# A change to a kernel

A Trainium2 kernel in raw Bass. Each change is traced through the code before it is run; then its result is given, and at the end why.

## The inputs

The reference program's inputs, by name, type and shape:

~~~text
x: float32 [6250, 256]
src: int32 [106250]
dst: int32 [106250]
edge_attr_2: float32 [106250, 2]
L0_gnn_W_forward: float32 [64, 256]
L0_gnn_W_reverse: float32 [64, 256]
L0_gnn_attn_forward: float32 [1, 4, 64]
L0_ffn_W_gat: float32 [256, 16]
L0_ffn_att_src: float32 [4, 4]
L0_ffn_att_dst: float32 [4, 4]
L0_ffn_b_gat: float32 [16]
L0_ffn_ln_gamma: float32 [16]
L0_ffn_ln_beta: float32 [16]
L0_ffn_W1: float32 [4, 256, 512]
L0_ffn_b1: float32 [4, 512]
L0_ffn_W2: float32 [4, 512, 256]
L0_ffn_b2: float32 [4, 256]
L0_ffn_edge_index: int32 [2, 131072]
L1_gnn_W: float32 [256, 256]
L1_gnn_b: float32 [256]
L1_gnn_bn_w: float32 [256]
L1_gnn_bn_b: float32 [256]
L1_ffn_router_w1: float32 [256, 128]
L1_ffn_router_b1: float32 [128]
L1_ffn_router_w2: float32 [128, 6]
L1_ffn_router_b2: float32 [6]
L1_ffn_expert_w1: float32 [6, 256, 256]
L1_ffn_expert_b1: float32 [6, 256]
L1_ffn_expert_w2: float32 [6, 256, 256]
L1_ffn_expert_b2: float32 [6, 256]
L1_ffn_expert_w3: float32 [6, 256, 256]
L1_ffn_expert_b3: float32 [6, 256]
~~~

## The kernel

This version passes the check below. Parts that the changes do not touch are left out, as marked.

~~~python
# ... lines 1 to 3 stand in the diff
F32 = mybir.dt.float32
I32 = mybir.dt.int32
ALU = mybir.AluOpType
ACT = mybir.ActivationFunctionType
AX = mybir.AxisListType
RED = bass.bass_isa.ReduceOp
P = 128
N = 6250
D = 256
KD = D // P
NB = 50
VB = N // P
VR = N - VB * P
T = 8
GE = P * T
E1 = 106250
G1 = 104
E2 = 131072 + N
G2 = 136
H = 4
OF = 64
MC = OF + H
AC = H * OF + H
W = 2 * P
EX0 = 4
HB = NB // 2
SC = EX0 * H + H
F0 = 512
M0 = F0 // P
# ... lines 33 to 38 stand in the diff
    def __call__(self, ins):
        self.mark(ins)
        self.eng.wait_ge(self.sem, self.base + self.n)
    def mark(self, ins):
        ins.then_inc(self.sem, 1)
        self.n += 1
# ... lines 45 to 58 stand in the diff
        st = m.sb("st", [P, NB, 6])
        t0 = m.sb("t0", [P, NB])
        t1 = m.sb("t1", [P, NB])
        stats_in = m.sem("stats_in")
        step = m.sem("step")
        var_ready = m.sem("var_ready")
        std_ready = m.sem("std_ready")
        block = stack.enter_context(nc.Block())
        @block.vector
        def _(dve):
            with dve.Fori(0, NB) as n:
                nc.vector.bn_stats(st[:, at(n), :], X[:, at(n), :]).then_inc(stats_in, 1)
# ... lines 71 to 76 left out
            nc.vector.tensor_scalar(t0[:, :], t0[:, :], 1.0 / D, LN_EPS, ALU.mult, ALU.add).then_inc(var_ready, 1)
# ... lines 78 to 82 left out
        def _(act):
            act.wait_ge(var_ready, 1)
            nc.scalar.activation(t1[:, :], t0[:, :], ACT.Sqrt).then_inc(std_ready, 1)
def normalize_project(nc, prefix, X, rstd, nmr, ident, wproj, ncol, table, tcol, keep, parts, k0,
                      HT):
    with ExitStack() as stack:
# ... lines 89 to 91 left out
        rows = [m.sb(f"rows{s}", [P, tcol]) for s in range(2)]
# ... lines 93 to 102 left out
        block = stack.enter_context(nc.Block())
# ... lines 104 to 140 left out
        def _(dve):
# ... lines 142 to 144 left out
            with dve.Fori(0, HB) as i:
                for s in range(2):
# ... lines 147 to 155 left out
                    nc.vector.tensor_copy(rows[s][:, :], psO[s][:, 0:tcol]).then_inc(rows_ready, 1)
        @block.sync
        def _(sp):
            for s in range(2):
                sp.sem_inc(stored[s], 16)
            with sp.Fori(0, HB) as i:
                for s in range(2):
                    n = i * 2 + s
                    sp.wait_ge(rows_ready, n + 3)
                    sp.dma_start(table[at(n, P), :], rows[s][:, :]).then_inc(stored[s], 16)
            for s in range(2):
                sp.wait_ge(stored[s], 16 * (HB + 1))
def gates(nc, prefix, S, GT, ex, tri):
    with ExitStack() as stack:
# ... lines 170 to 173 left out
        top = m.sb("top", [P, NB])
        d = m.sb("d", [P, NB, ex])
        step = m.sem("step")
        d_ready = m.sem("d_ready")
        exp_ready = m.sem("exp_ready")
        block = stack.enter_context(nc.Block())
        wide = [P, NB, ex, ex]
        @block.vector
        def _(dve):
# ... lines 183 to 186 left out
            nc.vector.tensor_tensor(d[:, :, :], S[:, :, :], top[:, :].unsqueeze(2).to_broadcast([P, NB, ex]),
                                    ALU.subtract).then_inc(d_ready, 1)
# ... lines 189 to 196 left out
            link(nc.vector.tensor_reduce(top[:, :], GT[:, :, :], AX.X, ALU.add))
            link(nc.vector.reciprocal(top[:, :], top[:, :]))
            link(nc.vector.tensor_tensor(GT[:, :, :], GT[:, :, :],
                                         top[:, :].unsqueeze(2).to_broadcast([P, NB, ex]), ALU.mult))
        @block.scalar
# ... lines 202 to 377 stand in the diff
        loaded = m.sem("loaded")
        step = m.sem("step")
        big_ready = m.sem("big_ready")
        all_ready = m.sem("all_ready")
        block = stack.enter_context(nc.Block())
        @block.sync
        def _(sp):
            sp.dma_start(attr[:, :, :], attr_in.rearrange("p (e c) -> p e c", c=2)).then_inc(loaded, 16)
# ... lines 386 to 391 stand in the diff
            nc.vector.tensor_reduce(big[:, 2 * H:], attr[:, :, :].rearrange("p e c -> p c e"), AX.X, ALU.max,
                                    apply_absolute_value=True).then_inc(big_ready, 1)
            dve.wait_ge(all_ready, 1)
            link(nc.vector.tensor_tensor(t0[:, :, :], all_big[:, 0:2 * H].rearrange("p (a h) -> p a h", a=2),
                                         all_big[:, 2 * H:].unsqueeze(2).to_broadcast([P, 2, H]), ALU.mult))
            link(nc.vector.tensor_tensor(shift[:, :], t0[:, 0, :], t0[:, 1, :], ALU.add))
        @block.gpsimd
# ... lines 399 to 416 stand in the diff
            link = Steps(dve, step)
# ... lines 418 to 427 stand in the diff
            for hd in range(H):
                link.mark(nc.vector.tensor_tensor(ACC[:, :, hd * OF:(hd + 1) * OF], ACC[:, :, hd * OF:(hd + 1) * OF],
# ... lines 430 to 443 stand in the diff
        top = m.sb("top", [P, H])
        all_top = m.sb("all_top", [P, H])
        t0 = m.sb("t0", [P, NB, H])
        rows = m.sb("rows", [P, NB, 2 * H])
        step = m.sem("step")
        top_ready = m.sem("top_ready")
        all_ready = m.sem("all_ready")
        rows_ready = m.sem("rows_ready")
        stored = m.sem("stored")
        block = stack.enter_context(nc.Block())
        @block.vector
        def _(dve):
            link = Steps(dve, step)
            nc.vector.tensor_reduce(top[:, :], keep[:, :, 0:H].rearrange("p n c -> p c n"), AX.X,
                                    ALU.max).then_inc(top_ready, 1)
            dve.wait_ge(all_ready, 1)
            link(nc.vector.tensor_tensor(t0[:, :, :], keep[:, :, H:2 * H],
                                         all_top[:, :].unsqueeze(1).to_broadcast([P, NB, H]), ALU.add))
            nc.vector.tensor_copy(rows[:, :, 0:H], keep[:, :, H:2 * H]).then_inc(rows_ready, 1)
# ... lines 463 to 465 left out
        def _(pool):
            pool.wait_ge(top_ready, 1)
            nc.gpsimd.partition_all_reduce(all_top[:, :], top[:, :], P, RED.max).then_inc(all_ready, 1)
        @block.sync
        def _(sp):
            sp.wait_ge(rows_ready, 2)
            sp.dma_start(table_dst.rearrange("(n p) c -> p n c", p=P), rows[:, :, :]).then_inc(stored, 16)
            sp.wait_ge(stored, 16)
def routing_graph(nc, prefix, table_src, table_dst, src_in, dst_in, AGG):
    with ExitStack() as stack:
        m = Mem(nc, stack, prefix)
        V = EX0 * H
        src = m.sb("src", [P, (G2 + 2) * T], I32)
        dst = m.sb("dst", [P, (G2 + 2) * T], I32)
# ... lines 480 to 482 left out
        iotai = m.sb("iotai", [P, W], I32)
        iota = m.sb("iota", [P, W])
        stage = [[m.sb(f"stage{s}{e}", [P, T], I32) for e in range(2)] for s in range(2)]
        rows = [m.sb(f"rows{s}", [P, T, V + H]) for s in range(2)]
        rowd = [m.sb(f"rowd{s}", [P, T, 2 * H]) for s in range(2)]
        hot = [m.sb(f"hot{s}", [P, T, W]) for s in range(2)]
        hoth = m.sb("hoth", [P, T, HB])
        sco = m.sb("sco", [P, T, H])
        sc2 = m.sb("sc2", [P, T, H])
        val = m.sb("val", [P, T, SC])
        wide = [m.sb(f"wide{s}", [P, T, HB, SC]) for s in range(2)]
        zero = m.sb("zero", [P, HB * SC])
        sums = m.ps("sums", [P, 2, 512])
        loaded = m.sem("loaded")
        iota_done = m.sem("iota_done")
        step = m.sem("step")
        staged = m.sem("staged")
        landed = [m.sem(f"landed{s}") for s in range(2)]
        rows_used = m.sem("rows_used")
        gathering = m.sem("gathering")
        scores_ready = m.sem("scores_ready")
        weights_ready = m.sem("weights_ready")
        zero_ready = m.sem("zero_ready")
        wide_ready = m.sem("wide_ready")
        summed = m.sem("summed")
        copied = m.sem("copied")
        block = stack.enter_context(nc.Block())
        @block.sync
        def _(sp):
            sp.dma_start(src[:, :], src_in).then_inc(loaded, 16)
            sp.dma_start(dst[:, :], dst_in).then_inc(loaded, 16)
# ... lines 514 to 545 left out
            def put(s, at_columns):
                for k, of in enumerate((src, dst)):
                    nc.vector.tensor_scalar(stage[s][k][:, :], of[:, at_columns], N - 1, 0,
                                            ALU.min, ALU.max).then_inc(staged, 1)
# ... lines 550 to 593 left out
        def _(act):
            def group(n, peeled):
                act.wait_ge(scores_ready, n + 1)
                if not peeled:
                    act.wait_ge(wide_ready, n)
                nc.scalar.activation(val[:, :, V:], sc2[:, :, :], ACT.Exp).then_inc(weights_ready, 1)
            group(0, True)
            with act.Fori(1, G2) as n:
                group(n, False)
# ... lines 603 to 621 left out
def routing_scores(nc, prefix, AGG, b_gat, gamma, beta, S):
    with ExitStack() as stack:
        m = Mem(nc, stack, prefix)
        V = EX0 * H
# ... lines 626 to 628 left out
        rec = m.sb("rec", [P, NB, H])
        t0 = m.sb("t0", [P, NB])
        t1 = m.sb("t1", [P, NB])
        step = m.sem("step")
        var_ready = m.sem("var_ready")
        std_ready = m.sem("std_ready")
        block = stack.enter_context(nc.Block())
# ... lines 636 to 659 left out
        def _(act):
            act.wait_ge(var_ready, 1)
            nc.scalar.activation(t1[:, :], t0[:, :], ACT.Sqrt).then_inc(std_ready, 1)
def experts(nc, prefix, X, HT, GT, ex, sizes, weights, biases, out_bias, funcs, out_dram):
    with ExitStack() as stack:
        m = Mem(nc, stack, prefix)
        L = len(sizes)
# ... lines 667 to 671 left out
        order = [(l, e - l) for e in range(ex + L) for l in reversed(range(L + 1)) if 0 <= e - l < ex]
# ... lines 673 to 683 left out
        block = stack.enter_context(nc.Block())
# ... lines 685 to 748 left out
            def _(sp):
                with sp.Fori(0, VB // 2) as i:
                    sp.wait_ge(y_added, i * (2 * ex) + (2 * ex + 4))
                    sp.dma_start(out_dram[at(i, W), :].rearrange("(b p) d -> p b d", p=P),
                                 X[:, at(i, 2), :]).then_inc(stored, 16)
                sp.wait_ge(y_added, (VB // 2 + 1) * (2 * ex) + 4)
                sp.dma_start(out_dram[VB * P:N, :], X[0:VR, VB, :]).then_inc(stored, 16)
                sp.wait_ge(stored, 16 * (VB // 2 + 1))
# ... lines 757 to 760 left out
        top = m.sb("top", [P, NB])
# ... lines 762 to 767 left out
        step = m.sem("step")
        d_ready = m.sem("d_ready")
        exp_ready = m.sem("exp_ready")
        block = stack.enter_context(nc.Block())
# ... lines 772 to 794 left out
        def _(act):
            act.sem_inc(hid_ready, 2)
            def pair(n, s):
                act.wait_ge(made, n + 1)
                act.wait_ge(logits_ready, n + 1)
                nc.scalar.activation(hid[s][:, :], psH[s][:, :], ACT.Relu, bias=b1[:, 0:1]).then_inc(hid_ready, 1)
            groups(act, pair)
            act.wait_ge(d_ready, 1)
            nc.scalar.activation(LG[:, :, :], LG[:, :, :], ACT.Exp).then_inc(exp_ready, 1)
# ... lines 804 to 827 left out
        block = stack.enter_context(nc.Block())
        @block.scalar
        def _(act):
            with act.Fori(0, NB) as n:
                nc.scalar.activation(ACC[:, at(n), :], X[:, at(n), :], ACT.Identity, bias=nmr[:, at(n)],
                                     scale=rstd[:, at(n)]).then_inc(ready, 1)
        @block.sync
        def _(sp):
            with sp.Fori(0, HB) as i:
                sp.wait_ge(ready, i * 2 + 2)
                sp.dma_start(table[at(i, W), :].rearrange("(b p) d -> p b d", p=P),
                             ACC[:, at(i, 2), :]).then_inc(stored, 16)
            sp.wait_ge(stored, 16 * HB)
# ... lines 841 to 843 left out
        rows = [m.sb(f"rows{s}", [P, D]) for s in range(2)]
# ... lines 845 to 858 left out
        step = m.sem("step")
# ... lines 860 to 864 left out
        added = m.sem("added")
        block = stack.enter_context(nc.Block())
# ... lines 867 to 958 left out
        loaded = m.sem("loaded")
        block = stack.enter_context(nc.Block())
        @block.sync
        def _(sp):
            for to, of in pairs:
                sp.dma_start(to, of).then_inc(loaded, 16)
            sp.wait_ge(loaded, 16 * len(pairs))
def constants(nc, prefix, ident, ACC, tri, ex):
    with ExitStack() as stack:
# ... lines 968 to 971 left out
        block = stack.enter_context(nc.Block())
        @block.gpsimd
        def _(pool):
            nc.gpsimd.memset(ident[:, :], 0.0).then_inc(zeroed, 1)
            pool.wait_ge(zeroed, 1)
            nc.gpsimd.affine_select(out=ident[:, :], in_=ident[:, :], compare_op=ALU.not_equal, fill=1.0,
                                    base=0, pattern=[[-1, P]], channel_multiplier=1).then_inc(ident_done, 1)
        @block.vector
        def _(dve):
            nc.vector.memset(ACC[:, :, :], 0.0)
            nc.vector.memset(tri[:, :, :], 0.0).then_inc(tri_zeroed, 1)
            dve.wait_ge(tri_zeroed, 1)
            for i in range(1, ex):
                nc.vector.memset(tri[:, i, 0:i], 1.0)
def score_columns(nc, prefix, wf, attn, wproj, wgat, att, wg):
    with ExitStack() as stack:
        m = Mem(nc, stack, prefix)
        V = EX0 * H
        prod = m.sb("prod", [P, KD, 2, V])
        psA = m.ps("psA", [P, 2, KD, H])
        made = m.sem("made")
        step = m.sem("step")
        block = stack.enter_context(nc.Block())
        @block.tensor
        def _(pe):
            for a in range(2):
                for k in range(KD):
                    last = nc.tensor.matmul(psA[:, a, k, :], wf[:, a, k * P:(k + 1) * P], attn[:, :],
                                            start=True, stop=True)
            last.then_inc(made, 1)
        @block.vector
        def _(dve):
# ... lines 1004 to 1007 left out
            dve.wait_ge(step, 2)
# ... lines 1009 to 1015 left out
def gnn_ffn(nc, x_in, src1, dst1, first1, attr, w_msg, w_rows, attn_t, w_gat, att, b_gat, gamma, beta,
            e0_w1, e0_b1, e0_w2, e0_b2, src2, dst2, w_gin, b_gin, bn_w, bn_b, r_w1, r_b1, r_w2, r_b2,
            e1_w1, e1_b1, e1_w2, e1_b2, e1_w3, e1_b3, out):
    V = EX0 * H
    t_msg = nc.dram_tensor("t_msg", [NB * P, 2 * MC], F32).ap()
    t_src = nc.dram_tensor("t_src", [NB * P, V + H], F32).ap()
    t_dst = nc.dram_tensor("t_dst", [NB * P, 2 * H], F32).ap()
    t_row = nc.dram_tensor("t_row", [NB * P, D], F32).ap()
    with ExitStack() as whole:
        g = Mem(nc, whole, "all")
        X = g.sb("X", [P, NB, D])
        rstd = g.sb("rstd", [P, NB])
        nmr = g.sb("nmr", [P, NB])
# ... lines 1029 to 1034 stand in the diff
            wproj = a.sb("wproj", [P, KD, 2 * MC])
# ... lines 1036 to 1047 stand in the diff
                    (wgat[:, :, :], w_gat), (att_b[:, :, :], att.partition_broadcast(P)),
                ])
# ... lines 1050 to 1058 stand in the diff
            S = a.sb("S", [P, NB, EX0])
            GT = a.sb("GT", [P, NB, EX0])
            layernorm_stats(nc, "ln1", X, rstd, nmr)
            with ExitStack() as part:
                q = Mem(nc, part, "rout")
                keep = q.sb("keep", [P, NB, 2 * H])
# ... lines 1065 to 1077 left out
            load(nc, "load2", [(w1[:, :, :, :], e0_w1), (w2[:, :, :, :], e0_w2), (b1[:, :, :], e0_b1),
                               (b2[:, :, :], e0_b2.partition_broadcast(P))])
            experts(nc, "ex0", X, HT, GT, EX0, [M0], [w1, w2], [b1], b2, [ACT.Gelu], None)
        with ExitStack() as layer:
            a = Mem(nc, layer, "l1g")
# ... lines 1083 to 1089 stand in the diff
            load(nc, "load3", [(wgin[:, :, :], w_gin)] + [
                (vec[k][:, :], v) for k, v in enumerate((b_gin, bn_w, bn_b))])
            batch_normalized(nc, "bn", X, ACC, HT, ident, wgin, *vec)
        with ExitStack() as layer:
            a = Mem(nc, layer, "l1f")
            HT = a.sb("HT", [P, KD, NB * P])
# ... lines 1096 to 1116 left out
def transpose_normalized(nc, prefix, X, rstd, nmr, ident, HT):
    with ExitStack() as stack:
# ... lines 1119 to 1124 left out
        block = stack.enter_context(nc.Block())
        @block.scalar
        def _(act):
            with act.Fori(0, HB) as i:
                for s in range(2):
                    n = i * 2 + s
                    act.wait_ge(h_turned, n + 1)
                    nc.scalar.activation(h[s][:, :], X[:, at(n), :], ACT.Identity, bias=nmr[:, at(n)],
                                         scale=rstd[:, at(n)]).then_inc(h_ready, 1)
# ... lines 1134 to 1145 left out
        def _(dve):
            dve.sem_inc(HT_ready, 2)
            with dve.Fori(0, HB) as i:
                for s in range(2):
                    n = i * 2 + s
                    dve.wait_ge(h_turned, n + 3)
                    nc.vector.tensor_copy(HT[:, :, at(n, P)], psT[s][:, :, :]).then_inc(HT_ready, 1)
# ... lines 1153 to 1166 left out
    src, dst = i["src"], i["dst"]
    wf, wr = i["L0_gnn_W_forward"], i["L0_gnn_W_reverse"]
    gap = np.zeros((D, H), wf.dtype)
# ... lines 1170 to 1204 left out
~~~

## The check

Each version is built for the chip and then run in the instruction-level simulator with its race detector on. The run must end, and the outputs must be finite and agree with the reference within bounds. A version can fail by a data race, a semaphore race, a deadlock, NaN or inf, wrong values, a read of memory that it has not written, or a refusal by the build. The simulator fills memory that was never written with NaN and refuses most reads of bytes that still belong to an earlier tile. The race detector takes semaphore waits and drains, with what follows from them, as order. Queue order serves between TensorE's matmuls and transposes, except in the row-tile case below; on another engine it does not order a compute instruction's write after an earlier compute instruction's read, whatever the distance. It also counts as data races, when nothing orders them, two engines on one PSUM bank and 32-partition quadrant, reads included; two matmuls from different row tiles of one tiling mode into one bank and quadrant; and two Pool instructions in which different Q7 cores both read or both write the same 16 partitions, the cores being counted from each operand's start partition. A wait on an engine's compute instruction covers its earlier compute instructions. Most reads of SBUF or PSUM bytes last written under another tensor's name are refused, padding included.

## Change 1, to the kernel above

~~~diff
--- before.py
+++ after.py
@@ -1,3 +1,4 @@
+import collections
 import concourse.bass as bass
 from concourse import mybir
 from contextlib import ExitStack
@@ -33,6 +34,7 @@
 EX1 = 6
 LN_EPS = 1e-5
 NEG = -3.0e38
+FAR = 40.0
 class Steps:
     def __init__(self, eng, sem, base=0):
         self.eng, self.sem, self.base, self.n = eng, sem, base, 0
@@ -45,14 +47,24 @@
 def at(i, k=1):
     return bass.ds(i * k, k)
 class Mem:
+    order = {}
     def __init__(self, nc, stack, prefix):
         self.nc, self.stack, self.prefix = nc, stack, prefix
+        self.sems, self.nums = [], []
+        self.waiting = Mem.order.setdefault(id(nc), collections.deque(nc.free_semaphores))
+        stack.callback(self.free_sems)
+    def free_sems(self):
+        if self.sems:
+            self.nc.clear_and_free_semaphores(self.sems)
+            self.waiting.extend(self.nums)
     def sb(self, name, shape, dt=F32):
         return self.stack.enter_context(self.nc.sbuf_tensor(f"{self.prefix}_{name}", shape, dt))
     def ps(self, name, shape):
         return self.stack.enter_context(self.nc.psum_tensor(f"{self.prefix}_{name}", shape, F32))
     def sem(self, name):
-        return self.stack.enter_context(self.nc.semaphore(f"{self.prefix}_{name}"))
+        self.nums.append(self.waiting.popleft())
+        self.sems.append(self.nc.alloc_semaphore(f"{self.prefix}_{name}", self.nums[-1]))
+        return self.sems[-1]
 def layernorm_stats(nc, prefix, X, rstd, nmr):
     with ExitStack() as stack:
         m = Mem(nc, stack, prefix)
@@ -202,176 +214,335 @@
         def _(act):
             act.wait_ge(d_ready, 1)
             nc.scalar.activation(d[:, :, :], d[:, :, :], ACT.Exp).then_inc(exp_ready, 1)
-def sorted_graph(nc, prefix, table, row, src_in, dst_in, first_in, body_columns, ACC, weigh):
-    with ExitStack() as stack:
-        m = Mem(nc, stack, prefix)
-        C = body_columns
-        src = m.sb("src", [P, (G1 + 2) * T], I32)
+def wait(eng, sem, n):
+    if not (isinstance(n, int) and n <= 0):
+        eng.wait_ge(sem, n)
+def when(eng, flag, body):
+    if flag is None:
+        body()
+    else:
+        set_ = eng.value_load(flag[0:1, 0:1], min_val=0, max_val=1)
+        with eng.If(set_ > 0):
+            body()
+def pairs(eng, count, body):
+    for s in range(2):
+        body(s, s)
+    with eng.Fori(1, count // 2) as i:
+        for s in range(2):
+            body(i * 2 + s, s)
+class Graph:
+    def __init__(self, m):
+        self.src = m.sb("src", [P, (G1 + 2) * T], I32)
+        self.rel = m.sb("rel", [P, G1 * T])
+        self.first = m.sb("first", [P, G1])
+        self.base = m.sb("base", [P, G1], I32)
+        self.off = m.sb("off", [P, G1])
+        self.stray = m.sb("stray", [P, 1], I32)
+        self.iota = m.sb("iota", [P, W])
+        self.diff = m.sb("diff", [P, W])
+def read_graph(nc, prefix, gr, src_in, dst_in, first_in):
+    with ExitStack() as stack:
+        m = Mem(nc, stack, prefix)
         dst = m.sb("dst", [P, G1 * T], I32)
-        rel = m.sb("rel", [P, G1 * T])
         first = m.sb("first", [P, G1], I32)
-        base = m.sb("base", [P, G1], I32)
         basef = m.sb("basef", [P, G1])
-        iota = m.sb("iota", [P, W])
         iotai = m.sb("iotai", [P, W], I32)
+        diffi = m.sb("diffi", [P, W], I32)
+        out0 = m.sb("out0", [P, G1 * T])
+        out1 = m.sb("out1", [P, G1 * T])
+        some = m.sb("some", [P, 1])
+        any_ = m.sb("any", [P, 1])
+        loaded = m.sem("loaded")
+        iota_done = m.sem("iota_done")
+        step = m.sem("step")
+        some_ready = m.sem("some_ready")
+        any_ready = m.sem("any_ready")
+        block = stack.enter_context(nc.Block())
+        @block.sync
+        def _(sp):
+            sp.dma_start(dst[:, :], dst_in).then_inc(loaded, 16)
+            sp.dma_start(first[:, :], first_in.partition_broadcast(P)).then_inc(loaded, 16)
+            sp.dma_start(gr.src[:, :], src_in).then_inc(loaded, 16)
+        @block.gpsimd
+        def _(pool):
+            nc.gpsimd.iota(iotai[:, :], pattern=[[1, W]], base=0, channel_multiplier=0).then_inc(iota_done, 1)
+            nc.gpsimd.iota(diffi[:, :], pattern=[[1, W]], base=0, channel_multiplier=-1).then_inc(iota_done, 1)
+            pool.wait_ge(some_ready, 1)
+            nc.gpsimd.partition_all_reduce(any_[:, :], some[:, :], P, RED.max).then_inc(any_ready, 1)
+        @block.vector
+        def _(dve):
+            dve.wait_ge(loaded, 48)
+            dve.wait_ge(iota_done, 2)
+            link = Steps(dve, step)
+            link.mark(nc.vector.tensor_copy(gr.iota[:, :], iotai[:, :]))
+            link.mark(nc.vector.tensor_copy(gr.diff[:, :], diffi[:, :]))
+            link.mark(nc.vector.tensor_copy(gr.first[:, :], first[:, :]))
+            link(nc.vector.tensor_single_scalar(gr.base[:, :], first[:, :], 7, ALU.arith_shift_right))
+            link(nc.vector.tensor_scalar(gr.base[:, :], gr.base[:, :], VB, 0, ALU.min, ALU.max))
+            link(nc.vector.tensor_scalar(basef[:, :], gr.base[:, :], float(P), None, ALU.mult))
+            link(nc.vector.tensor_tensor(gr.off[:, :], gr.first[:, :], basef[:, :], ALU.subtract))
+            link(nc.vector.tensor_tensor(gr.rel[:, :].rearrange("p (g t) -> p g t", t=T),
+                                         dst[:, :].rearrange("p (g t) -> p g t", t=T),
+                                         gr.first[:, :].unsqueeze(2).to_broadcast([P, G1, T]), ALU.subtract))
+            link(nc.vector.tensor_scalar(out0[:, :], gr.rel[:, :], 0.0, None, ALU.is_lt))
+            link(nc.vector.scalar_tensor_tensor(out1[:, :], gr.rel[:, :], float(P), out0[:, :], ALU.is_ge, ALU.add))
+            link(nc.vector.scalar_tensor_tensor(out0[:, :], dst[:, :], 0.0, out1[:, :], ALU.is_ge, ALU.mult))
+            nc.vector.tensor_reduce(some[:, :], out0[:, :], AX.X, ALU.max).then_inc(some_ready, 1)
+            dve.wait_ge(any_ready, 1)
+            link(nc.vector.tensor_copy(gr.stray[:, :], any_[:, :]))
+class Weigh:
+    def __init__(self, attr, shift, smax):
+        self.attr, self.shift, self.smax = attr, shift, smax
+def sorted_graph(nc, prefix, table, row, gr, C, ACC, weigh, flag=None):
+    with ExitStack() as stack:
+        m = Mem(nc, stack, prefix)
         stage = [m.sb(f"stage{s}", [P, T], I32) for s in range(2)]
         rows = [m.sb(f"rows{s}", [P, T, row]) for s in range(2)]
-        hot = [m.sb(f"hot{s}", [P, T, W]) for s in range(2)]
-        sums = [m.ps(f"sums{s}", [P, 2, 512]) for s in range(2)]
+        hot = [m.sb(f"hot{s}", [P, T, P]) for s in range(2)]
+        move = [m.sb(f"move{s}", [P, W]) for s in range(2)]
+        wsum = [m.sb(f"wsum{s}", [P, C]) for s in range(2)]
+        psW = [m.ps(f"psW{s}", [P, 512]) for s in range(2)]
+        psB = [m.ps(f"psB{s}", [P, 2, 512]) for s in range(2)]
         if weigh:
-            attr_in, shift, smax = weigh
-            attr = m.sb("attr", [P, G1 * T, 2])
             val = [m.sb(f"val{s}", [P, T, C]) for s in range(2)]
             prod = m.sb("prod", [P, T, 2, MC])
             msg = m.sb("msg", [P, T, MC])
             sco = m.sb("sco", [P, T, H])
         else:
             val = rows
-        loaded = m.sem("loaded")
-        iota_done = m.sem("iota_done")
         step = m.sem("step")
         src_staged = m.sem("src_staged")
+        gathering = m.sem("gathering")
         landed = [m.sem(f"landed{s}") for s in range(2)]
         rows_used = m.sem("rows_used")
-        gathering = m.sem("gathering")
         hot_ready = m.sem("hot_ready")
+        move_ready = m.sem("move_ready")
         scores_ready = m.sem("scores_ready")
         weights_ready = m.sem("weights_ready")
         val_ready = m.sem("val_ready")
         summed = m.sem("summed")
+        wsum_ready = m.sem("wsum_ready")
+        moved = m.sem("moved")
         added = m.sem("added")
         block = stack.enter_context(nc.Block())
-        @block.sync
-        def _(sp):
-            sp.dma_start(src[:, :], src_in).then_inc(loaded, 16)
-            sp.dma_start(dst[:, :], dst_in).then_inc(loaded, 16)
-            sp.dma_start(first[:, :], first_in.partition_broadcast(P)).then_inc(loaded, 16)
-            if weigh:
-                sp.dma_start(attr[:, :, :], attr_in.rearrange("p (e c) -> p e c", c=2)).then_inc(loaded, 16)
         @block.gpsimd
         def _(pool):
-            nc.gpsimd.iota(iotai[:, :], pattern=[[1, W]], base=0, channel_multiplier=0).then_inc(iota_done, 1)
-            def gather(i, s, peeled):
-                n = i * 2 + s
+            def gather(n, s):
                 pool.wait_ge(src_staged, n + 1)
-                if not peeled:
-                    pool.wait_ge(rows_used if weigh else summed, n - 1)
+                wait(pool, rows_used if weigh else summed, n - 1)
                 pool.sem_inc(gathering, 1)
                 for t in range(T):
                     pool.indirect_dma_start(
                         out=rows[s][:, t, :], out_offset=None, in_=table,
                         in_offset=bass.IndirectOffsetOnAxis(ap=stage[s][:, t:t + 1], axis=0),
                     ).then_inc(landed[s], 16)
-            for s in range(2):
-                gather(0, s, True)
-            with pool.Fori(1, G1 // 2) as i:
-                for s in range(2):
-                    gather(i, s, False)
-        @block.vector
-        def _(dve):
-            dve.wait_ge(loaded, 64 if weigh else 48)
-            dve.wait_ge(iota_done, 1)
-            link = Steps(dve, step)
-            link(nc.vector.tensor_single_scalar(base[:, :], first[:, :], 7, ALU.arith_shift_right))
-            link(nc.vector.tensor_scalar(base[:, :], base[:, :], VB, 0, ALU.min, ALU.max))
-            link(nc.vector.tensor_scalar(basef[:, :], base[:, :], float(P), None, ALU.mult))
-            link(nc.vector.tensor_tensor(rel[:, :].rearrange("p (g t) -> p g t", t=T),
-                                         dst[:, :].rearrange("p (g t) -> p g t", t=T),
-                                         basef[:, :].unsqueeze(2).to_broadcast([P, G1, T]), ALU.subtract))
-            link(nc.vector.tensor_copy(iota[:, :], iotai[:, :]))
-            if weigh:
-                link(nc.vector.memset(smax[:, :, :], NEG))
-            setup = link.n
-            for s in range(2):
-                nc.vector.tensor_scalar(stage[s][:, :], src[:, s * T:(s + 1) * T], N - 1, 0,
+            when(pool, flag, lambda: pairs(pool, G1, gather))
+        @block.vector
+        def _(dve):
+            def put(n, s):
+                nc.vector.tensor_scalar(stage[s][:, :], gr.src[:, at(n, T)], N - 1, 0,
                                         ALU.min, ALU.max).then_inc(src_staged, 1)
-            LINKS = 3 if weigh else 0
             def add_sums(n, s):
-                b = dve.value_load(base[0:1, at(n)], min_val=0, max_val=VB)
-                dve.wait_ge(summed, n + 1)
-                if not (isinstance(n, int) and n == 0):
-                    dve.wait_ge(added, n)
+                b = dve.value_load(gr.base[0:1, at(n)], min_val=0, max_val=VB)
+                dve.wait_ge(moved, n + 1)
+                wait(dve, added, n)
                 nc.vector.tensor_tensor(ACC[:, bass.ds(b, 2), :], ACC[:, bass.ds(b, 2), :],
-                                        sums[s][:, :, 0:C], ALU.add).then_inc(added, 1)
-            def group(i, s, peeled):
-                n = i * 2 + s
-                link = Steps(dve, step, setup + n * LINKS)
-                if not peeled:
-                    dve.wait_ge(summed, n - 1)
-                nc.vector.tensor_tensor(hot[s][:, :, :], iota[:, :].unsqueeze(1).to_broadcast([P, T, W]),
-                                        rel[:, at(n, T)].unsqueeze(2).to_broadcast([P, T, W]),
+                                        psB[s][:, :, 0:C], ALU.add).then_inc(added, 1)
+            STEPS = 3 if weigh else 0
+            def group(n, s):
+                link = Steps(dve, step, n * STEPS)
+                wait(dve, summed, n - 1)
+                nc.vector.tensor_tensor(hot[s][:, :, :], gr.iota[:, 0:P].unsqueeze(1).to_broadcast([P, T, P]),
+                                        gr.rel[:, at(n, T)].unsqueeze(2).to_broadcast([P, T, P]),
                                         ALU.is_equal).then_inc(hot_ready, 1)
-                dve.wait_ge(landed[s], i * 16 * T + 16 * T)
-                nc.vector.tensor_scalar(stage[s][:, :], src[:, at(n + 2, T)], N - 1, 0,
-                                        ALU.min, ALU.max).then_inc(src_staged, 1)
+                wait(dve, moved, n - 1)
+                nc.vector.tensor_scalar(move[s][:, :], gr.diff[:, :], gr.off[:, at(n)], None,
+                                        ALU.is_equal).then_inc(move_ready, 1)
+                if not (isinstance(n, int) and n < 2):
+                    add_sums(n - 2, s)
+                dve.wait_ge(landed[s], (n - s) * (8 * T) + 16 * T)
+                put(n + 2, s)
                 if weigh:
                     nc.vector.tensor_tensor(prod[:, :, :, :],
                                             rows[s][:, :, :].rearrange("p t (a c) -> p t a c", a=2),
-                                            attr[:, at(n, T), :].unsqueeze(3).to_broadcast([P, T, 2, MC]),
+                                            weigh.attr[:, at(n, T), :].unsqueeze(3).to_broadcast([P, T, 2, MC]),
                                             ALU.mult).then_inc(rows_used, 1)
                     dve.wait_ge(rows_used, n + 1)
+                    wait(dve, val_ready, n)
                     link(nc.vector.tensor_tensor(msg[:, :, :], prod[:, :, 0, :], prod[:, :, 1, :], ALU.add))
                     nsc = msg[:, :, OF:MC]
-                    link.mark(nc.vector.tensor_tensor(smax[:, :, :], smax[:, :, :], nsc, ALU.max))
+                    link.mark(nc.vector.tensor_tensor(weigh.smax[:, :, :], weigh.smax[:, :, :], nsc, ALU.max))
                     link(nc.vector.scalar_tensor_tensor(sco[:, :, :], nsc, 0.2, nsc, ALU.mult, ALU.max))
-                    assert link.n == LINKS
+                    assert link.n == STEPS
                     nc.vector.tensor_tensor(sco[:, :, :], sco[:, :, :],
-                                            shift[:, :].unsqueeze(1).to_broadcast([P, T, H]),
+                                            weigh.shift[:, :].unsqueeze(1).to_broadcast([P, T, H]),
                                             ALU.subtract).then_inc(scores_ready, 1)
-                if not (peeled and s == 0):
-                    add_sums(n - 1, 1 - s)
-                if weigh:
                     dve.wait_ge(weights_ready, n + 1)
                     for hd in range(H):
                         last = nc.vector.tensor_tensor(
                             val[s][:, :, hd * OF:(hd + 1) * OF], msg[:, :, 0:OF],
                             val[s][:, :, H * OF + hd:H * OF + hd + 1].to_broadcast([P, T, OF]), ALU.mult)
                     last.then_inc(val_ready, 1)
-            for s in range(2):
-                group(0, s, True)
-            with dve.Fori(1, G1 // 2) as i:
-                for s in range(2):
-                    group(i, s, False)
-            add_sums(G1 - 1, 1)
-        if weigh:
-            @block.scalar
-            def _(act):
-                def group(i, s, peeled):
-                    n = i * 2 + s
+            def body():
+                for s in range(2):
+                    put(s, s)
+                pairs(dve, G1, group)
+                for n in (G1 - 2, G1 - 1):
+                    add_sums(n, n % 2)
+            when(dve, flag, body)
+        @block.scalar
+        def _(act):
+            def take_window(n, s):
+                act.wait_ge(summed, n + 1)
+                wait(act, moved, n - 1)
+                nc.scalar.activation(wsum[s][:, :], psW[s][:, 0:C], ACT.Copy).then_inc(wsum_ready, 1)
+            def group(n, s):
+                if weigh:
                     act.wait_ge(scores_ready, n + 1)
-                    if not peeled:
-                        act.wait_ge(summed, n - 1)
+                    wait(act, summed, n - 1)
                     nc.scalar.activation(val[s][:, :, H * OF:C], sco[:, :, :], ACT.Exp).then_inc(weights_ready, 1)
-                for s in range(2):
-                    group(0, s, True)
-                with act.Fori(1, G1 // 2) as i:
-                    for s in range(2):
-                        group(i, s, False)
+                if not (isinstance(n, int) and n < 1):
+                    take_window(n - 1, 1 - s)
+            def body():
+                pairs(act, G1, group)
+                take_window(G1 - 1, 1)
+            when(act, flag, body)
         @block.tensor
         def _(pe):
-            def group(i, s, peeled):
-                n = i * 2 + s
+            def onto_blocks(n, s):
+                pe.wait_ge(wsum_ready, n + 1)
+                pe.wait_ge(move_ready, n + 1)
+                wait(pe, added, n - 1)
+                for half in range(2):
+                    last = nc.tensor.matmul(psB[s][:, half, 0:C], move[s][:, half * P:(half + 1) * P], wsum[s][:, :],
+                                            start=True, stop=True)
+                last.then_inc(moved, 1)
+            def group(n, s):
                 pe.wait_ge(hot_ready, n + 1)
                 if weigh:
                     pe.wait_ge(val_ready, n + 1)
                 else:
-                    pe.wait_ge(landed[s], i * 16 * T + 16 * T)
-                if not peeled:
-                    pe.wait_ge(added, n - 1)
-                for half in range(2):
+                    pe.wait_ge(landed[s], (n - s) * (8 * T) + 16 * T)
+                wait(pe, wsum_ready, n - 1)
+                for t in range(T):
+                    last = nc.tensor.matmul(psW[s][:, 0:C], hot[s][:, t, :], val[s][:, t, :],
+                                            start=(t == 0), stop=(t == T - 1))
+                last.then_inc(summed, 1)
+                if not (isinstance(n, int) and n < 1):
+                    onto_blocks(n - 1, 1 - s)
+            def body():
+                pairs(pe, G1, group)
+                onto_blocks(G1 - 1, 1)
+            when(pe, flag, body)
+def stray_edges(nc, prefix, table, row, gr, C, ACC, weigh, flag):
+    with ExitStack() as stack:
+        m = Mem(nc, stack, prefix)
+        stage = m.sb("stage", [P, T], I32)
+        rows = m.sb("rows", [P, T, row])
+        hot = m.sb("hot", [P, T, W])
+        d = m.sb("d", [P, T])
+        inside = m.sb("inside", [P, T])
+        node = m.sb("node", [P, T])
+        psB = m.ps("psB", [P, 2, 512])
+        if weigh:
+            val = m.sb("val", [P, T, C])
+            prod = m.sb("prod", [P, T, 2, MC])
+            msg = m.sb("msg", [P, T, MC])
+            sco = m.sb("sco", [P, T, H])
+        else:
+            val = rows
+        step = m.sem("step")
+        staged = m.sem("staged")
+        gathering = m.sem("gathering")
+        landed = m.sem("landed")
+        scores_ready = m.sem("scores_ready")
+        weights_ready = m.sem("weights_ready")
+        hot_ready = m.sem("hot_ready")
+        summed = m.sem("summed")
+        rows_seen = m.sem("rows_seen")
+        block = stack.enter_context(nc.Block())
+        STEPS = 5 + (3 + H if weigh else 0) + HB * 2
+        @block.gpsimd
+        def _(pool):
+            def body():
+                with pool.Fori(0, G1) as g:
+                    pool.wait_ge(staged, g + 1)
+                    pool.sem_inc(gathering, 1)
                     for t in range(T):
-                        last = nc.tensor.matmul(sums[s][:, half, 0:C], hot[s][:, t, half * P:(half + 1) * P],
-                                                val[s][:, t, :], start=(t == 0), stop=(t == T - 1))
-                last.then_inc(summed, 1)
-            for s in range(2):
-                group(0, s, True)
-            with pe.Fori(1, G1 // 2) as i:
-                for s in range(2):
-                    group(i, s, False)
-def attention_bound(nc, prefix, keep, attr_in, shift):
-    with ExitStack() as stack:
-        m = Mem(nc, stack, prefix)
-        attr = m.sb("attr", [P, G1 * T, 2])
+                        pool.indirect_dma_start(
+                            out=rows[:, t, :], out_offset=None, in_=table,
+                            in_offset=bass.IndirectOffsetOnAxis(ap=stage[:, t:t + 1], axis=0),
+                        ).then_inc(landed, 16)
+            when(pool, flag, body)
+        @block.vector
+        def _(dve):
+            def body():
+                with dve.Fori(0, G1) as g:
+                    nc.vector.tensor_scalar(stage[:, :], gr.src[:, at(g, T)], N - 1, 0,
+                                            ALU.min, ALU.max).then_inc(staged, 1)
+                    link = Steps(dve, step, g * STEPS)
+                    rel = gr.rel[:, at(g, T)]
+                    link(nc.vector.tensor_scalar(d[:, :], rel, gr.first[:, at(g)], None, ALU.add))
+                    link(nc.vector.tensor_scalar(inside[:, :], rel, float(P), None, ALU.is_lt))
+                    link(nc.vector.scalar_tensor_tensor(inside[:, :], rel, 0.0, inside[:, :], ALU.is_ge, ALU.mult))
+                    link(nc.vector.scalar_tensor_tensor(inside[:, :], d[:, :], 1.0, inside[:, :], ALU.add, ALU.mult))
+                    link.mark(nc.vector.tensor_tensor(node[:, :], d[:, :], inside[:, :], ALU.subtract))
+                    if weigh:
+                        dve.wait_ge(landed, g * (16 * T) + 16 * T)
+                        link(nc.vector.tensor_tensor(prod[:, :, :, :],
+                                                     rows[:, :, :].rearrange("p t (a c) -> p t a c", a=2),
+                                                     weigh.attr[:, at(g, T), :].unsqueeze(3).to_broadcast([P, T, 2, MC]),
+                                                     ALU.mult))
+                        link(nc.vector.tensor_tensor(msg[:, :, :], prod[:, :, 0, :], prod[:, :, 1, :], ALU.add))
+                        nsc = msg[:, :, OF:MC]
+                        link(nc.vector.scalar_tensor_tensor(sco[:, :, :], nsc, 0.2, nsc, ALU.mult, ALU.max))
+                        nc.vector.tensor_tensor(sco[:, :, :], sco[:, :, :],
+                                                weigh.shift[:, :].unsqueeze(1).to_broadcast([P, T, H]),
+                                                ALU.subtract).then_inc(scores_ready, 1)
+                        dve.wait_ge(weights_ready, g + 1)
+                        for hd in range(H):
+                            link.mark(nc.vector.tensor_tensor(
+                                val[:, :, hd * OF:(hd + 1) * OF], msg[:, :, 0:OF],
+                                val[:, :, H * OF + hd:H * OF + hd + 1].to_broadcast([P, T, OF]), ALU.mult))
+                    fixed = link.n
+                    with dve.Fori(0, HB) as b:
+                        link = Steps(dve, step, g * STEPS + b * 2 + fixed)
+                        dve.wait_ge(step, link.base)
+                        nc.vector.tensor_tensor(hot[:, :, :], gr.iota[:, :].unsqueeze(1).to_broadcast([P, T, W]),
+                                                node[:, :].unsqueeze(2).to_broadcast([P, T, W]),
+                                                ALU.is_equal).then_inc(hot_ready, 1)
+                        dve.wait_ge(hot_ready, g * HB + b + 1)
+                        link.mark(nc.vector.tensor_scalar(node[:, :], node[:, :], float(-W), None, ALU.add))
+                        dve.wait_ge(summed, g * HB + b + 1)
+                        link.mark(nc.vector.tensor_tensor(ACC[:, at(b, 2), :], ACC[:, at(b, 2), :],
+                                                          psB[:, :, 0:C], ALU.add))
+            when(dve, flag, body)
+        if weigh:
+            @block.scalar
+            def _(act):
+                def body():
+                    with act.Fori(0, G1) as g:
+                        act.wait_ge(scores_ready, g + 1)
+                        nc.scalar.activation(val[:, :, H * OF:C], sco[:, :, :], ACT.Exp).then_inc(weights_ready, 1)
+                when(act, flag, body)
+        @block.tensor
+        def _(pe):
+            def body():
+                with pe.Fori(0, G1) as g:
+                    if not weigh:
+                        pe.wait_ge(landed, g * (16 * T) + 16 * T)
+                        pe.sem_inc(rows_seen, 1)
+                    with pe.Fori(0, HB) as b:
+                        pe.wait_ge(hot_ready, g * HB + b + 1)
+                        for half in range(2):
+                            for t in range(T):
+                                last = nc.tensor.matmul(psB[:, half, 0:C], hot[:, t, half * P:(half + 1) * P],
+                                                        val[:, t, :], start=(t == 0), stop=(t == T - 1))
+                        last.then_inc(summed, 1)
+            when(pe, flag, body)
+def attention_bound(nc, prefix, keep, attr_in, attr, shift, smax):
+    with ExitStack() as stack:
+        m = Mem(nc, stack, prefix)
         big = m.sb("big", [P, 2 * H + 2])
         all_big = m.sb("all_big", [P, 2 * H + 2])
         t0 = m.sb("t0", [P, 2, H])
@@ -386,6 +557,7 @@
         @block.vector
         def _(dve):
             link = Steps(dve, step)
+            link(nc.vector.memset(smax[:, :, :], NEG))
             nc.vector.tensor_reduce(big[:, 0:2 * H], keep[:, :, :].rearrange("p n c -> p c n"), AX.X, ALU.max,
                                     apply_absolute_value=True).then_inc(big_ready, 1)
             dve.wait_ge(loaded, 16)
@@ -399,18 +571,16 @@
         def _(pool):
             pool.wait_ge(big_ready, 2)
             nc.gpsimd.partition_all_reduce(all_big[:, :], big[:, :], P, RED.max).then_inc(all_ready, 1)
-def attention_finish(nc, prefix, X, ACC, shift, smax):
+def attention_gap(nc, prefix, gr, shift, smax, gap, again, again_stray):
     with ExitStack() as stack:
         m = Mem(nc, stack, prefix)
         top = m.sb("top", [P, H])
         all_top = m.sb("all_top", [P, H])
-        eps = m.sb("eps", [P, H])
-        rec = m.sb("rec", [P, NB, H])
+        far = m.sb("far", [P, H])
+        most = m.sb("most", [P, 1])
         step = m.sem("step")
         top_ready = m.sem("top_ready")
         all_ready = m.sem("all_ready")
-        gap_ready = m.sem("gap_ready")
-        eps_ready = m.sem("eps_ready")
         block = stack.enter_context(nc.Block())
         @block.vector
         def _(dve):
@@ -418,10 +588,39 @@
             nc.vector.tensor_reduce(top[:, :], smax[:, :, :].rearrange("p t h -> p h t"), AX.X,
                                     ALU.max).then_inc(top_ready, 1)
             dve.wait_ge(all_ready, 1)
-            link(nc.vector.scalar_tensor_tensor(eps[:, :], all_top[:, :], 0.2, all_top[:, :], ALU.mult, ALU.max))
-            nc.vector.tensor_tensor(eps[:, :], eps[:, :], shift[:, :], ALU.subtract).then_inc(gap_ready, 1)
+            link(nc.vector.scalar_tensor_tensor(top[:, :], all_top[:, :], 0.2, all_top[:, :], ALU.mult, ALU.max))
+            link(nc.vector.tensor_tensor(gap[:, :], top[:, :], shift[:, :], ALU.subtract))
+            link(nc.vector.tensor_scalar(far[:, :], gap[:, :], -FAR, None, ALU.is_lt))
+            link(nc.vector.tensor_reduce(most[:, :], far[:, :], AX.X, ALU.max))
+            link(nc.vector.tensor_copy(again[:, :], most[:, :]))
+            link(nc.vector.tensor_tensor(again_stray[:, :], most[:, :], gr.stray[:, :], ALU.mult))
+            link(nc.vector.scalar_tensor_tensor(far[:, :], gap[:, :], most[:, 0:1], shift[:, :], ALU.mult, ALU.add))
+            link(nc.vector.tensor_copy(shift[:, :], far[:, :]))
+            link(nc.vector.tensor_scalar(far[:, :], gap[:, :], most[:, 0:1], None, ALU.mult))
+            link(nc.vector.tensor_tensor(gap[:, :], gap[:, :], far[:, :], ALU.subtract))
+        @block.gpsimd
+        def _(pool):
+            pool.wait_ge(top_ready, 1)
+            nc.gpsimd.partition_all_reduce(all_top[:, :], top[:, :], P, RED.max).then_inc(all_ready, 1)
+def zero_sums(nc, prefix, ACC, flag):
+    with ExitStack() as stack:
+        block = stack.enter_context(nc.Block())
+        @block.vector
+        def _(dve):
+            when(dve, flag, lambda: nc.vector.memset(ACC[:, :, :], 0.0))
+def attention_finish(nc, prefix, X, ACC, gap):
+    with ExitStack() as stack:
+        m = Mem(nc, stack, prefix)
+        eps = m.sb("eps", [P, H])
+        rec = m.sb("rec", [P, NB, H])
+        step = m.sem("step")
+        eps_ready = m.sem("eps_ready")
+        block = stack.enter_context(nc.Block())
+        @block.vector
+        def _(dve):
+            link = Steps(dve, step)
             dve.wait_ge(eps_ready, 1)
-            link(nc.vector.tensor_scalar(eps[:, :], eps[:, :], 1e-10, 1e-37, ALU.mult, ALU.max))
+            link(nc.vector.tensor_scalar(eps[:, :], eps[:, :], 1e-10, None, ALU.mult))
             link(nc.vector.tensor_tensor(rec[:, :, :], ACC[:, :, H * OF:AC],
                                          eps[:, :].unsqueeze(1).to_broadcast([P, NB, H]), ALU.add))
             link(nc.vector.reciprocal(rec[:, :, :], rec[:, :, :]))
@@ -430,14 +629,9 @@
                                                   rec[:, :, hd:hd + 1].to_broadcast([P, NB, OF]), ALU.mult))
             dve.wait_ge(step, link.n)
             link(nc.vector.tensor_tensor(X[:, :, :], X[:, :, :], ACC[:, :, 0:D], ALU.add))
-        @block.gpsimd
-        def _(pool):
-            pool.wait_ge(top_ready, 1)
-            nc.gpsimd.partition_all_reduce(all_top[:, :], top[:, :], P, RED.max).then_inc(all_ready, 1)
         @block.scalar
         def _(act):
-            act.wait_ge(gap_ready, 1)
-            nc.scalar.activation(eps[:, :], eps[:, :], ACT.Exp).then_inc(eps_ready, 1)
+            nc.scalar.activation(eps[:, :], gap[:, :], ACT.Exp).then_inc(eps_ready, 1)
 def routing_tables(nc, prefix, keep, table_dst):
     with ExitStack() as stack:
         m = Mem(nc, stack, prefix)
@@ -1029,6 +1223,7 @@
         ident = g.sb("ident", [P, P])
         tri = g.sb("tri", [P, EX1, EX1])
         wg = g.sb("wg", [P, KD, V + 2 * H])
+        gr = Graph(g)
         with ExitStack() as layer:
             a = Mem(nc, layer, "l0g")
             ACC = a.sb("ACC", [P, NB, AC])
@@ -1036,12 +1231,17 @@
             keep = a.sb("keep", [P, NB, 2 * H])
             shift = a.sb("shift", [P, H])
             smax = a.sb("smax", [P, T, H])
+            gap = a.sb("gap", [P, H])
+            again = a.sb("again", [P, 1], I32)
+            again_stray = a.sb("again_stray", [P, 1], I32)
+            factors = a.sb("factors", [P, G1 * T, 2])
             with ExitStack() as first:
                 f = Mem(nc, first, "prep")
                 wf = f.sb("wf", [OF, 2, D])
                 attn = f.sb("attn", [OF, H])
                 wgat = f.sb("wgat", [P, KD, V])
                 att_b = f.sb("att", [P, 2, V])
+                read_graph(nc, "graph", gr, src1, dst1, first1)
                 constants(nc, "const", ident, ACC, tri, EX1)
                 load(nc, "load0", [
                     (X[:, :, :], x_in), (wproj[:, :, :], w_msg), (wf[:, :, :], w_rows), (attn[:, :], attn_t),
@@ -1050,9 +1250,15 @@
                 score_columns(nc, "scols", wf, attn, wproj, wgat, att_b, wg)
             layernorm_stats(nc, "ln0", X, rstd, nmr)
             normalize_project(nc, "proj0", X, rstd, nmr, ident, wproj, 2 * MC, t_msg, 2 * MC, keep, 2, OF, None)
-            attention_bound(nc, "bound", keep, attr, shift)
-            sorted_graph(nc, "att", t_msg, 2 * MC, src1, dst1, first1, AC, ACC, (attr, shift, smax))
-            attention_finish(nc, "attfin", X, ACC, shift, smax)
+            attention_bound(nc, "bound", keep, attr, factors, shift, smax)
+            weigh = Weigh(factors, shift, smax)
+            sorted_graph(nc, "att", t_msg, 2 * MC, gr, AC, ACC, weigh)
+            stray_edges(nc, "attst", t_msg, 2 * MC, gr, AC, ACC, weigh, gr.stray)
+            attention_gap(nc, "gap", gr, shift, smax, gap, again, again_stray)
+            zero_sums(nc, "zsums", ACC, again)
+            sorted_graph(nc, "atta", t_msg, 2 * MC, gr, AC, ACC, weigh, again)
+            stray_edges(nc, "attsta", t_msg, 2 * MC, gr, AC, ACC, weigh, again_stray)
+            attention_finish(nc, "attfin", X, ACC, gap)
         with ExitStack() as layer:
             a = Mem(nc, layer, "l0f")
             HT = a.sb("HT", [P, KD, NB * P])
@@ -1083,7 +1289,8 @@
             ACC = a.sb("ACC", [P, NB, D])
             layernorm_stats(nc, "ln2", X, rstd, nmr)
             normalize(nc, "norm", X, rstd, nmr, ACC, t_row)
-            sorted_graph(nc, "gin", t_row, D, src1, dst1, first1, D, ACC, None)
+            sorted_graph(nc, "gin", t_row, D, gr, D, ACC, None)
+            stray_edges(nc, "ginst", t_row, D, gr, D, ACC, None, gr.stray)
             HT = a.sb("HT", [P, KD, NB * P])
             wgin = a.sb("w", [P, KD, D])
             vec = [a.sb(f"vec{k}", [P, KD]) for k in range(3)]
~~~

### Trace

1. The hunks in order.
- `import collections`, `FAR = 40.0`: a module and a constant.
- `Mem`: semaphore numbers come from a rotating deque; `free_sems` clears and frees them at stack exit.
- `wait`, `when`, `pairs`, `Graph`: helpers, plus persistent `src, rel, first, base, off, stray, iota, diff`.
- `read_graph`: loads and index arithmetic, run once, and a stray flag.
- `sorted_graph`: a 128-row window in `psW`, copied to `wsum`, moved into two blocks by `move` into `psB`; optional flag.
- `stray_edges`: edges outside the window, under a flag.
- `attention_bound`, `attention_gap`, `zero_sums`, `attention_finish`: `smax` memset moved; gap, rerun flags, zeroing, no 1e-37 floor.
- `gnn_ffn`: new tensors and calls.

2. `Mem`. Is a semaphore cleared while its block still runs? `stack.callback(self.free_sems)` is registered in the constructor, before `stack.enter_context(nc.Block())`, so the block unwinds first. Could the next block increment a number whose clear is still pending? `self.waiting.popleft()` takes the oldest number and `extend` puts freed ones last, so reuse is many blocks away. `zero_sums` makes no `Mem` and uses no semaphore. How the builder treats an explicit number is not printed, so nothing is charged there.

3. `pairs` is also a parameter name in `load`; `for to, of in pairs` there reads the local one. No clash.

4. `read_graph`. Three DMAs add 48 to `loaded`, and the only wait is for 48. Two iotas, then `iota_done` 2. `base` through `out0` are each chained by `link(...)`, so every read follows a completed write. `out0` is overwritten after the chained `out1` read it. The Pool reduction waits `some_ready`; the copy to `gr.stray` waits `any_ready`. Values: rel = dst - first; stray means dst >= 0 with rel < 0 or rel >= 128. The mark on `gr.first` is covered by the next `link`, which waits the whole count. Every `Graph` byte is written here first, under the same tensor name.

5. `sorted_graph` geometry. `diff[w, j] = j - w` and `move[w, j] = (j - w == off)`, with off = first - 128*base, 0 to 127 for a valid start. Row w goes to j = w + off, at most 254, inside 256 columns. `base` stops at VB = 48, so `bass.ds(b, 2)` ends at block 49. PSUM: `psW` 2 banks and `psB` 4, six of eight. Each accumulation group has a bank to itself; C is 260 or 256, under 512.

6. First trips, n = 0 and 1. `wait(...)` skips n - 1 = -1 and 0. DVE puts stage 0 and 1, makes hot 0 and move 0, waits `landed[0]` 128, puts stage for 2, and so on to val 0. PE group 0 sums; ACT group 0 takes no window. DVE n = 1 needs no `moved`. PE group 1 sums, then `onto_blocks(0, 0)` waits `wsum_ready` 1, which ACT gives in group 1 after `summed` 1.

7. Middle trip, n = 50, s = 0. DVE waits `summed` 49 (group 48) before `hot[0]`, and `moved` 49 before `move[0]`. Does DVE wait on something that needs its own group 50? `moved` 49 comes from `onto_blocks(48)` in PE group 49, needing `val_ready` 50 (DVE group 49), `wsum_ready` 49 (ACT group 49, after `scores_ready` 50) and `added` 47 (`add_sums(46)`, in DVE group 48). All come from DVE groups at or below 49, so the suspicion of a cycle is answered by those counts.

8. Buffers on that trip. `wsum[0]`: ACT's `take_window(50)` waits `moved` 49, so group 48's reader is done. `psW[0]`: PE waits `wsum_ready` 49, the copy of window 48. `psB[0]`: `onto_blocks(50)` waits `added` 49, the add of 48. `rows[0]`: Pool waits `rows_used` 49. `prod` is rewritten after the previous `link` on `msg`; `msg` after `wait(dve, val_ready, n)`; `sco` after the previous `weights_ready`; `val[0]` by ACT after `summed` 49, then by DVE after `weights_ready` 51. ACT on `psW` and DVE on `psB` never share a bank with the PE write allowed at the time.

9. `landed[s]` in the unweighted form is waited by both DVE and PE. Could gather n + 2 add early? Pool needs `src_staged` n + 3, put after DVE's wait, and `summed` n + 1, after PE's wait. Both waits precede the new increments. With (n - s)*64 + 128 at n = 50: 3328 = 26 * 128, the right total.

10. Last trip, n = 103. `put(105)` reads columns 840 to 847 of 848. Then `take_window(103, 1)`, `onto_blocks(103, 1)` (needs `added` 102, from `add_sums(101)` in group 103) and the adds of 102 and 103 finish. No wait is left short.

11. `stray_edges` counts. Weighted: 5 + 3 + 4 + 50 = 62 steps; the body has 4 links and 1 mark, 3 links, 4 marks, and 2 marks for each of 25 trips. Unweighted: 55, matching too. `dve.wait_ge(step, link.base)` at each inner trip covers the previous `ACC` add and node shift, so the new hot cannot let PE overwrite `psB` before it is read. `hot` is rewritten after `summed`; the node shift follows `hot_ready`. For g = 1 the stage write follows `landed` (weighted) or PE's `landed` through `summed` (unweighted), so the gather has read its indices and `rows` is free.

12. Does a stray edge count twice or never? inside becomes (d + 1) or 0; node = d - inside gives -1 for windowed edges, dst otherwise. Node falls by 256 per trip for 25 trips, covering 6400 rows. Each edge lands once.

13. Flags. All waits and increments sit inside `when`, so a zero flag leaves no engine waiting. `gr.stray`, `again` and `again_stray` are int32 from an earlier block, each completed by a `link`.

14. `attention_gap`. `top` is overwritten after `all_ready`; everything else is linked. If any head has gap < -40, shift becomes shift + gap for all heads, gap becomes 0, and the pass repeats on a zeroed `ACC`. Is the dropped floor a divide by zero for a node without edges? eps is at least about e^-40 * 1e-10, 4e-28, a normal float, so the reciprocal is finite. `smax` sees every edge, strays included, in the first pass, and its memset in `attention_bound` is linked before use.

15. Space in the attention layer: globals about 62.5 KB with `Graph` (10020 bytes), layer 61.5 KB, `sorted_graph` 44.4 KB: about 168 KB against roughly 208 KiB in the Trainium skill's SBUF page. The second expert layer also carries the 10 KB; its tensors are left out, so that total cannot be formed.

16. New operands: `gr.off[:, at(n)]` is a [P, 1] fp32 pointer scalar; `wsum` is an ACT copy from PSUM to SBUF; Pool touches no PSUM. The last two are legal by the Trainium skill's PSUM page.

17. No fault follows from the printed lines. The riskiest new access is PE's rewrite of `psB[s]`, closed by `wait(pe, added, n - 1)`. Residual doubt rests on the unseen second expert layer's space and the semaphore allocator. The forecast is a pass.

Verdict before the run: it passes the check (chance of passing: 77 in 100).

### Result

The version passed the check.

## Why change 1 passed

A near version failed with a semaphore race:

~~~text
SemaphoreRace: DVE (I-115) increments semaphore 102:const_tri_zeroed from 0 to 1 but is not ordered after Pool (I-103), which cleared it: on hardware the increment may land before that and be discarded.
~~~

From that version to this one:

~~~diff
--- before.py
+++ after.py
@@ -1,2 +1,3 @@
+import collections
 import concourse.bass as bass
 from concourse import mybir
@@ -47,11 +48,14 @@
     return bass.ds(i * k, k)
 class Mem:
+    order = {}
     def __init__(self, nc, stack, prefix):
         self.nc, self.stack, self.prefix = nc, stack, prefix
-        self.sems = []
+        self.sems, self.nums = [], []
+        self.waiting = Mem.order.setdefault(id(nc), collections.deque(nc.free_semaphores))
         stack.callback(self.free_sems)
     def free_sems(self):
         if self.sems:
             self.nc.clear_and_free_semaphores(self.sems)
+            self.waiting.extend(self.nums)
     def sb(self, name, shape, dt=F32):
         return self.stack.enter_context(self.nc.sbuf_tensor(f"{self.prefix}_{name}", shape, dt))
@@ -59,5 +63,6 @@
         return self.stack.enter_context(self.nc.psum_tensor(f"{self.prefix}_{name}", shape, F32))
     def sem(self, name):
-        self.sems.append(self.nc.alloc_semaphore(f"{self.prefix}_{name}"))
+        self.nums.append(self.waiting.popleft())
+        self.sems.append(self.nc.alloc_semaphore(f"{self.prefix}_{name}", self.nums[-1]))
         return self.sems[-1]
 def layernorm_stats(nc, prefix, X, rstd, nmr):
~~~

The near version broke in `Mem`, not in the new pipeline. `free_sems` clears a stack's semaphores at its exit, and without the deque the next block may draw the same numbers at once.

In `constants`, DVE's first increment is `nc.vector.memset(tri[:, :, :], 0.0).then_inc(tri_zeroed, 1)`. No printed DVE wait stands before it in that block.

The near version called `alloc_semaphore` without a number. Its message says that DVE (I-115) raised semaphore 102 without being ordered after the Pool clear (I-103). The rule is the message's: an increment not ordered after the clear may be discarded. The number likely came from `read_graph`, the block just before; the message does not name the earlier owner.

In the passing version `self.waiting.popleft()` takes the number that has waited longest, and `self.waiting.extend(self.nums)` puts freed ones at the back. A number then returns only after other blocks, whose cross-engine waits likely order its next user after the clear. The deque is no wait itself; the passing run shows that the distance sufficed here.

The pipeline holds by its counts: at n = 50, PE waits `added` 49 before it rewrites `psB[0]`.

On a chip. No chip run of this version is shown, and a pass in the simulator leaves that open.

The trace in hindsight. The forecast was right. Step 2 decided it: it asked about a number "whose clear is still pending" and named `popleft` and `extend`. It stopped at "reuse is many blocks away", uncounted, and did not say what orders the number's next increment after the clear. Step 17 then called the `psB` rewrite the riskiest access, while the near run broke in the semaphore allocation.

The recount confirms 3328, columns 840 to 847 of 848, 62 and 55 steps, 10020 bytes for `Graph`, and 168364 bytes in the attention layer.

Step 2 left the builder's handling of an explicit number open, and step 15 the second expert layer's space. The pass settles both for the build and the simulator.

To carry over. When a change clears and frees semaphores at block exit, check for each reused number whether its first new increment is ordered after the clear; allocation that reuses the longest-freed number helps only through the waits and drains that lie between, with what follows from them.
